# A change to a kernel

A Trainium2 kernel in raw Bass. Each change is traced through the code before it is run; then its result is given, and at the end why.

## The inputs

From the reference program:

~~~python
kernel_name = 'mk_gps_d2_gnn_r16_c71a63'
~~~

The reference program's inputs, by name, type and shape:

~~~text
x: float32 [625, 512]
src: int32 [20000]
dst: int32 [20000]
edge_weight: float32 [20000]
L0_gnn_weight: float32 [512, 512]
L0_mix_Wq: float32 [512, 512]
L0_mix_bq: float32 [512]
L0_mix_Wk: float32 [512, 512]
L0_mix_bk: float32 [512]
L0_mix_Wv: float32 [512, 512]
L0_mix_bv: float32 [512]
L0_mix_Wp: float32 [512, 512]
L0_mix_bp: float32 [512]
L0_ffn_ln1_g: float32 [512]
L0_ffn_ln1_b: float32 [512]
L0_ffn_Wq: float32 [512, 512]
L0_ffn_bq: float32 [512]
L0_ffn_Wk: float32 [512, 512]
L0_ffn_bk: float32 [512]
L0_ffn_Wv: float32 [512, 512]
L0_ffn_bv: float32 [512]
L0_ffn_Wo: float32 [512, 512]
L0_ffn_bo: float32 [512]
L0_ffn_gate_W: float32 [512, 8]
L0_ffn_gate_b: float32 [8]
L0_ffn_W1: float32 [8, 512, 2048]
L0_ffn_b1: float32 [8, 2048]
L0_ffn_W2: float32 [8, 2048, 512]
L0_ffn_b2: float32 [8, 512]
L1_gnn_Wq: float32 [2, 512, 512]
L1_gnn_bq: float32 [2, 512]
L1_gnn_Wk: float32 [2, 512, 512]
L1_gnn_Wv: float32 [2, 512, 512]
L1_gnn_Wo: float32 [2, 512, 512]
L1_gnn_bo: float32 [2, 512]
L1_gnn_W1: float32 [2, 128, 512]
L1_gnn_b1: float32 [2, 128]
L1_gnn_W2: float32 [2, 512, 128]
L1_gnn_b2: float32 [2, 512]
L1_gnn_g1: float32 [2, 512]
L1_gnn_beta1: float32 [2, 512]
L1_gnn_g2: float32 [2, 512]
L1_gnn_beta2: float32 [2, 512]
L1_gnn_ln_g: float32 [512]
L1_gnn_ln_b: float32 [512]
L1_mix_qkv_weight: float32 [1536, 512]
L1_mix_proj_weight: float32 [512, 512]
L1_mix_proj_bias: float32 [512]
L1_ffn_Wg: float32 [512, 8]
L1_ffn_W1: float32 [8, 512, 128]
L1_ffn_b1: float32 [8, 128]
L1_ffn_W2: float32 [8, 128, 512]
L1_ffn_b2: float32 [8, 512]
~~~

## The kernel

This version passes the check below. Parts that the changes do not touch are left out, as marked.

~~~python
from contextlib import ExitStack
import concourse.bass as bass
from concourse import mybir
F32 = mybir.dt.float32
BF16 = mybir.dt.bfloat16
FP16 = mybir.dt.float16
I32 = mybir.dt.int32
U32 = mybir.dt.uint32
F32R = mybir.dt.float32r
ALU = mybir.AluOpType
ACT = mybir.ActivationFunctionType
AX = mybir.AxisListType.X
N = 625
D = 512
P = 128
KC = D // P
NC = 5
NP = N // NC
# ... lines 19 to 22 left out
EX = 8
FF = 2048
FC = FF // P
# ... lines 26 to 29 left out
HD = 64
PAIRS = D // (2 * HD)
ASCALE = HD ** -0.5
HALF = [(0, 312), (312, 313)]
EVEN = [(0, 312), (312, 314)]
WIDE = [(0, 512), (512, 113)]
WMIN = 64
NO_EDGE = 1.0e30
EPS = 1e-5
COLS = {}
# ... lines 40 to 44 left out
    COLS[_name] = (_n, _w)
    _n += _w
NCOL = _n
ROWS = {n: i for i, n in enumerate(
# ... lines 49 to 63 left out
FIRST = {}
COUNT = {s: k for s, k, _ in STAGES}
# ... lines 66 to 70 left out
def build(nc, ins, out):
    ctx = ExitStack()
    with ctx:
        def sem(name):
            return ctx.enter_context(nc.semaphore(name))
        def sb(name, shape, dt=F32):
            return ctx.enter_context(nc.sbuf_tensor(name, shape, dt))
        xres = sb("xres", [NP, NC, D])
        cnt_adj = sb("cnt_adj", [NP, NC, N])
        ident = sb("ident", [P, P])
        cols = sb("cols", [P, NCOL])
        rows = sb("rows", [NP, len(ROWS), D])
        gate_b = sb("gate_b", [NP, EX])
        onesf = sb("onesf", [P, P])
# ... lines 85 to 91 left out
        small = sb("small", [P, 688])
        idx = sb("idx", [NP, NC], U32)
        bounds = sb("bounds", [1, 2, EX], I32)
        tiles = sb("tiles", [1, 3, EX], I32)
        AR = 8192 + 30901
        with nc.sbuf_tensor("one_dst", [NP, GT, 3, P], F32R) as one_dst_r, \
                nc.sbuf_tensor("one_src", [NP, GT, N + 1], F32R) as one_src_r:
            pass
        arena = sb("arena", [P, AR])
        def at(off, p, *dims):
            n = 1
            for d in dims:
                n *= d
            v = arena[0:p, off:off + n]
            if len(dims) == 2:
                return v.rearrange("p (a b) -> p a b", b=dims[1])
            if len(dims) == 3:
                return v.rearrange("p (a b c) -> p a b c", b=dims[1], c=dims[2])
            return v
        o_ring = 8192
        o_T = o_ring + 2 * KC * D
        o_N = o_T + 3 * KC * N
        o_A = o_N + 3 * NC * D
        o_M = o_A + 8500
# ... lines 116 to 124 stand in the diff
            n = 1
            for d in dims:
                n *= d
            w = n if dt in (F32, I32) else (n + 1) // 2
            v = arena[0:p, oa[0]:oa[0] + w]
            oa[0] += w
            assert oa[0] <= o_M
            if dt != F32:
                v = v.bitcast(dt)[:, 0:n]
            if len(dims) == 2:
                return v.rearrange("p (a b) -> p a b", b=dims[1])
            if len(dims) == 3:
                return v.rearrange("p (a b c) -> p a b c", b=dims[1], c=dims[2])
            return v
        srci, dsti = take(NP, ET, dt=I32), take(NP, ET, dt=I32)
        wgt = take(NP, ET)
        srcf, dstf, dstr = take(NP, ET), take(NP, ET), take(NP, NC, ET)
        wpart = take(NP, 2, ET)
        ind, ind2 = take(NP, NC, ET), take(NP, NC, ET)
        iota_src, iota_dst = take(NP, N + 1, dt=FP16), take(NP, NP + 1, dt=BF16)
        zero_bf = take(NP, P, dt=BF16)
        zero_rows_sb = take(TT, D)
# ... lines 147 to 160 stand in the diff
        mz = take(NP, 2, 8)
        Q2 = at(o_N + NC * D, P, KC, N)
        N4 = at(o_M, NP, NC, D)
        hid = at(o_A, P, N)
        GN = at(o_A + 3000, NP, NC, D)
        EW1 = [at(0, P, KC, FF), at(o_ring + 8192, P, KC, FF)]
        EW2 = [at(o_ring, P, FC, D), at(o_ring + 16384, P, FC, D)]
        o_E = o_ring + 3 * 8192
        xs = at(o_E, TT, D)
        xsT = at(o_E + 1024, P, KC, TT)
        hT = at(o_E + 1280, P, FC, TT)
        hs = at(o_E + 2304, P, FF // 2)
        ys = at(o_E + 3328, P, D // 2)
        eb2 = [at(o_E + 3584 + i * D // 2, P, D // 2) for i in range(2)]
        assert o_E + 3584 + D <= AR
        yg = at(o_N, NP, NC, D)
# ... lines 177 to 183 left out
        psum = ctx.enter_context(nc.psum_tensor("psum", [P, 8 * 512], F32))
        def bank(b, p, w, off=0):
            return psum[0:p, 512 * b + off:512 * b + off + w]
        xs_dram = nc.dram_tensor("token_rows", [(MAXT + 2) * TT, D], F32, kind="Internal").ap()
        ys_dram = nc.dram_tensor("expert_rows", [MAXT * TT, D], F32, kind="Internal").ap()
        unit_full, freed_a, freed_v = sem("unit_full"), sem("freed_a"), sem("freed_v")
        ld_edges, ld_x, ld_const = sem("ld_edges"), sem("ld_x"), sem("ld_const")
        ld_ring = [sem(f"ld_ring{i}") for i in range(2)]
        ld_ff = sem("ld_ff")
        consts = sem("consts")
        dve, actc = sem("dve"), sem("actc")
        ln_var, ln_sd, ln_out = sem("ln_var"), sem("ln_sd"), sem("ln_out")
        bn_var, bn_sd, bn_out = sem("bn_var"), sem("bn_sd"), sem("bn_out")
        range_full, range_ready, chunk_ind = sem("range_full"), sem("range_ready"), sem("chunk_ind")
        hot_ready = [sem(f"hot_ready{c}") for c in range(NC)]
        hot_free = [sem(f"hot_free{c}") for c in range(NC)]
        hot_plain = [sem(f"hot_plain{c}") for c in range(NC)]
        hot_scaled = [sem(f"hot_scaled{c}") for c in range(NC)]
        adj_full, adj_out = sem("adj_full"), sem("adj_out")
# ... lines 203 to 214 stand in the diff
        M = {n: sem(f"moe_{n}") for n in (
            "first0", "first1", "second0", "second1", "xs", "xsT", "xsTv", "h", "hs", "hT", "ha", "y", "yv",
            "st", "done")}
        p_top, pb_l = sem("p_top"), sem("pb_l")
        gl_in, gl_out = sem("gl_in"), sem("gl_out")
        h_in, h_g = sem("h_in"), sem("h_g")
        l1w, b2w = sem("l1w"), sem("b2w")
        x_done, stored = sem("x_done"), sem("stored")
        def full(eng, stage, i):
            eng.wait_ge(unit_full, FIRST[stage] + i % COUNT[stage] + 1)
        def stage_out(eng, stage, upto=None):
            last = FIRST[stage] + (COUNT[stage] if upto is None else upto) - 1
            for e, s in (("a", freed_a), ("v", freed_v)):
                if e in UNIT[FIRST[stage]:last + 1]:
                    eng.wait_ge(s, freed_count(e, last))
# ... lines 230 to 233 left out
        nbq = small[:, 600:600 + 3 * KC]
        block = ctx.enter_context(nc.Block())
        col = lambda name, i=0: cols[:, COLS[name][0] + i:COLS[name][0] + i + 1]
        row = lambda name: rows[:, ROWS[name], :]
        @block.sync
        def _(sp):
            sp.dma_start(srci, ins["src"]).then_inc(ld_edges, 16)
            sp.dma_start(dsti, ins["dst"]).then_inc(ld_edges, 16)
            sp.dma_start(wgt, ins["edge_w"]).then_inc(ld_edges, 16)
            sp.dma_start(xres[:], ins["x"]).then_inc(ld_x, 16)
            sp.dma_start(ring[0], ins["gnnW"]).then_inc(ld_ring[0], 16)
            sp.dma_start(ring[1], ins["mixWq"]).then_inc(ld_ring[1], 16)
            sp.dma_start(cols[:], ins["cols"]).then_inc(ld_const, 16)
            sp.dma_start(rows[:], ins["rows"].partition_broadcast(NP)).then_inc(ld_const, 16)
            sp.dma_start(gate_b[:], ins["gate_b"].partition_broadcast(NP)).then_inc(ld_const, 16)
            sp.dma_start(b2rows[:], ins["l1_b2"]).then_inc(ld_const, 16)
            sp.dma_start(gateW[:, 0:KC * EX], ins["gateW"]).then_inc(ld_const, 16)
            sp.dma_start(gateW1[:, 0:KC * EX], ins["gateW1"]).then_inc(ld_const, 16)
            def ring_load(n):
                full(sp, RING[n - 2][1], -1)
                sp.dma_start(ring[n % 2], ins[RING[n][0]]).then_inc(ld_ring[n % 2], 16)
# ... lines 255 to 273 stand in the diff
            def first_weights(buf, expert):
                sp.dma_start(EW1[buf], ins["moeW1"][expert]).then_inc(M[f"first{buf}"], 16)
            def second_weights(buf, expert):
                sp.dma_start(EW2[buf], ins["moeW2"][expert]).then_inc(M[f"second{buf}"], 16)
                for q in range(2):
                    sp.dma_start(eb2[buf][q * TT:(q + 1) * TT, :],
                                 ins["moe_b2"][expert, q * (D // 2):(q + 1) * (D // 2)].partition_broadcast(TT)
                                 ).then_inc(M[f"second{buf}"], 16)
            full(sp, "ao", -1)
            second_weights(0, 0)
            full(sp, "gate0", -1)
# ... lines 285 to 288 left out
            with sp.Fori(0, EX // 2 - 1) as i:
# ... lines 290 to 297 left out
            def ff_loads(l):
                sp.dma_start(ffW1[:], ins[f"ffW1_{l}"]).then_inc(ld_ff, 16)
                sp.dma_start(ffW2[:], ins[f"ffW2_{l}"]).then_inc(ld_ff, 16)
            def later_loads():
# ... lines 302 to 304 left out
                sp.dma_start(l1W1, ins["l1W1"]).then_inc(l1w, 16)
                sp.dma_start(l1W2, ins["l1W2"]).then_inc(l1w, 16)
# ... lines 307 to 321 left out
        def _(pool):
# ... lines 323 to 330 left out
            pool.memset(onesf[:], 1.0).then_inc(consts, 1)
            pool.memset(zero_bf, 0.0).then_inc(consts, 1)
            pool.memset(twos[:], 2.0).then_inc(consts, 1)
            pool.memset(ident[:], 0.0).then_inc(consts, 1)
# ... lines 335 to 350 left out
            for c in range(NC):
                full(pool, "tT", c)
                pool.tensor_tensor(N3[:, c, :], N3[:, c, :], row("ln1_g"), ALU.mult).then_inc(token_rows, 1)
            for c in range(NC):
                pool.wait_ge(token_rows, c + 1)
                pool.tensor_tensor(N3[:, c, :], N3[:, c, :], row("ln1_b"), ALU.add).then_inc(token_rows, 1)
# ... lines 357 to 369 left out
            with pool.Fori(0, total_tiles) as g:
                pool.wait_ge(M["xsT"], g + 2)
                pool.dma_start(xs, xs_dram[bass.ds((g + 2) * TT, TT), :]).then_inc(M["xs"], 16)
# ... lines 373 to 379 left out
            pool.nop().then_inc(M["done"], 1)
            for c in range(NC):
                pool.indirect_dma_start(
                    out=yg[:, c, :], out_offset=None, in_=ys_dram,
                    in_offset=bass.IndirectOffsetOnAxis(ap=idx[:, c:c + 1], axis=0)).then_inc(gathered[c], 16)
            pool.wait_ge(ln_out, 4 * NC)
            for n, name in enumerate(["ln_b", "proj_b"]):
                for c in range(NC):
                    if n:
                        pool.wait_ge(x_biased, c + 1)
                    pool.tensor_tensor(xres[:, c, :], xres[:, c, :], row(name), ALU.add).then_inc(x_biased, 1)
# ... lines 391 to 393 left out
        def _(pe):
# ... lines 395 to 497 left out
            stage_out(pe, "mk")
            stage_out(pe, "mv")
            key_values("mkv", N1, N3)
            stage_out(pe, "mq")
            stage_out(pe, "mkv")
            query_products("mo", T2, 130)
            rows_to_cols("moT", N2, lambda c: stage_out(pe, "mo", 2 * c + 2))
            stage_out(pe, "moT")
            product_rows("mp", T3, 4)
            rows_to_cols("yT", N1, lambda c: pe.wait_ge(ln_out, NC + c + 1))
# ... lines 508 to 596 stand in the diff
            stage_out(pe, "tT")
            def gates(stage, srcT, W):
                b = take_bank(stage, 0)
                for c in range(NC):
                    for k in range(KC):
                        mm = pe.matmul(bank(b, NP, WMIN, WMIN * c), srcT[:, k, c * NP:(c + 1) * NP],
# ... lines 603 to 610 left out
            for d in range(1, NC + 1):
                mm = pe.matmul(bank(b, NP, EX * (NC + 1 - d), EX * d), onesf[0:NP, 0:NP],
# ... lines 613 to 615 left out
            pe.nop().then_inc(M["y"], 1)
# ... lines 617 to 728 left out
        def _(act):
            def chunk_view(b):
                return bank(b, P, KC * NP).rearrange("p (k n) -> p k n", k=KC)
            def cols_out(stage, dst):
                for c in range(NC):
                    full(act, stage, c)
                    act.activation(dst[:, :, c * NP:(c + 1) * NP], chunk_view(unit_bank(stage, c)),
                                   ACT.Copy).then_inc(freed_a, 1)
            def rows_out(stage, dst, func=ACT.Copy):
                for c in range(NC):
                    full(act, stage, c)
                    act.activation(dst[:, c, :], bank(unit_bank(stage, c), NP, D), func).then_inc(freed_a, 1)
# ... lines 741 to 745 left out
            for c in range(NC):
                first = act.value_load(bounds[0:1, 0, c:c + 1], min_val=0, max_val=EG - 1)
                k = act.value_load(bounds[0:1, 1, c:c + 1], min_val=1, max_val=EG)
                with act.Fori(0, k) as j:
                    g = nc.s_assert_within(first + j, 0, EG - 1,
                                           skip_runtime_bounds_check_because="a chunk's groups end below EG")
                    for s in range(GT):
                        act.wait_ge(hot_plain[c], j * GT + s + 1)
                        e = bass.ds(g * GT + s, 1)
                        for v in range(2):
                            done = act.activation(one_dst_r[:, s, v, 0:NP], one_dst_r[:, s, 2, 0:NP], ACT.Copy,
                                                  scale=wpart[:, v, e])
# ... lines 758 to 760 left out
                for q in range(4):
                    o, w = HALF[q % 2]
                    dst = (Wrows if q < 2 else cnt_adj)[:, c, o:o + w]
                    act.activation(dst, bank(b0 + q, NP, w), ACT.Copy).then_inc(adj_out, 1)
            cols_out("xnT0", T1)
            rows_out("hp", N2)
# ... lines 767 to 772 stand in the diff
                act.activation(fm[0:p, 1, 0:w], fm[0:p, 0, 0:w], ACT.Exp).then_inc(fm_exp, 1)
            cols_out("moT", T3)
            deviation(1)
# ... lines 776 to 839 stand in the diff
            deviation(2)
            for c in range(NC):
                full(act, "tT", c)
                for k in range(KC):
                    i_ = act.activation(T3[:, k, c * NP:(c + 1) * NP], bank(unit_bank("tT", c), P, NP, NP * k),
                                        ACT.Identity, bias=col("ln1_b", k), scale=col("ln1_g", k))
                i_.then_inc(freed_a, 1)
            act.wait_ge(gl_in, 1)
            act.activation(small[0:NP, 240:280], small[0:NP, 160:200], ACT.Exp).then_inc(gl_out, 1)
            act.wait_ge(slots_ready, 1)
            act.activation(small[0:1, 94:95], onesf[0:1, 0:1], ACT.Gelu_apprx_tanh)
            with act.Fori(0, EX) as e:
                k = act.value_load(tiles[0:1, 0, bass.ds(e, 1)], min_val=1, max_val=KT)
                b0 = act.value_load(tiles[0:1, 1, bass.ds(e, 1)], min_val=0, max_val=MAXT - 1)
                with act.Fori(0, k) as j:
                    g = b0 + j
                    act.wait_ge(M["y"], g + 1)
                    for b in range(2):
                        act.wait_ge(M["hT"], g * 2 + b + 1)
                        for j4 in range(4):
                            for q in range(2):
                                f = q * (FC // 2) + b * 4 + j4
                                done = act.activation(hT[:, f, :], bank(2 + b, P, TT, P * j4 + TT * q),
                                                      ACT.Gelu_apprx_tanh,
                                                      bias=cols[:, bass.ds(e * FC + (COLS["moe_b1"][0] + f), 1)])
# ... lines 865 to 870 left out
            for l in range(2):
# ... lines 872 to 877 left out
                for h, (o, w) in enumerate(HALF):
                    full(act, f"ffa{l}", h)
                    act.activation(hid[:, o:o + w], bank(unit_bank(f"ffa{l}", h), P, w), ACT.Relu,
                                   bias=col(f"b1{l}")).then_inc(freed_a, 1)
# ... lines 882 to 894 left out
            act.activation(small[0:NP, 240:280], small[0:NP, 160:200], ACT.Exp).then_inc(gl_out, 1)
            for w in range(2):
                for h, (o, n) in enumerate([(0, 4 * NP), (4 * NP, NP)]):
                    full(act, "pb", 2 * w + h)
                    act.activation(PB[:, w, o:o + n], bank(unit_bank("pb", 2 * w + h), P, n), ACT.Copy).then_inc(freed_a, 1)
            for n in range(16):
                f, h = divmod(n, 2)
                w = HALF[h][1]
                for q in range(2):
                    act.wait_ge(h_in, 2 * n + q + 1)
                    act.activation(hb[:, 2 + q, 0:w], hb[:, q, 0:w], ACT.Gelu, bias=col("l1_b1", f)).then_inc(h_g, 1)
        @block.vector
        def _(ve):
            done = [0]
            def link(ins_):
                done[0] += 1
                ins_.then_inc(dve, 1)
                ve.wait_ge(dve, done[0])
            def chunk_stats(src, c):
                return ve.bn_stats(small[0:NP, 6 * c:6 * c + 6], src[:, c, :])
            def layer_norm(n, src, dst, stats=True):
# ... lines 916 to 923 left out
                ve.tensor_scalar(small[0:NP, 30:35], mv[:, :, 1], EPS, None, ALU.add).then_inc(ln_var, 1)
# ... lines 925 to 936 left out
            ve.scalar_tensor_tensor(ind2, dstr, float(NP), ind, ALU.is_lt, ALU.mult).then_inc(chunk_ind, 1)
# ... lines 938 to 960 left out
            for c in range(NC):
                first = ve.value_load(bounds[0:1, 0, c:c + 1], min_val=0, max_val=EG - 1)
                k = ve.value_load(bounds[0:1, 1, c:c + 1], min_val=1, max_val=EG)
                with ve.Fori(0, k) as j:
                    g = nc.s_assert_within(first + j, 0, EG - 1,
                                           skip_runtime_bounds_check_because="a chunk's groups end below EG")
                    for s in range(GT):
                        ve.wait_ge(hot_free[c], j * GT + s + 1)
                        e = bass.ds(g * GT + s, 1)
                        ve.tensor_scalar(one_dst_r[:, s, 2, 0:NP], iota_dst[:, 0:NP], dstr[:, c, e], None,
                                         ALU.is_equal).then_inc(hot_plain[c], 1)
                        ve.tensor_scalar(one_src_r[:, s, :], iota_src[:, :], srcf[:, e], None,
                                         ALU.is_equal).then_inc(hot_ready[c], 1)
# ... lines 974 to 979 stand in the diff
                                             ALU.max, ALU.add)
                i_.then_inc(freed_v, 1)
            ve.wait_ge(ld_const, 16 * 6)
            for n in range(8):
                m, h = divmod(n, 2)
                o, w = HALF[h]
                full(ve, "mq", n)
                b = unit_bank("mq", n)
                ve.tensor_scalar(fm[:, 0, 0:w], bank(b, P, w), col("mix_bq", m), 0.0, ALU.add, ALU.min).then_inc(fm_min, 1)
                link(ve.tensor_scalar(fm[:, 2, 0:w], bank(b, P, w), col("mix_bq", m), 1.0, ALU.add, ALU.add))
# ... lines 990 to 993 left out
            for c in range(NC):
                full(ve, "mk", c)
# ... lines 996 to 1001 left out
            for c in range(NC):
                full(ve, "mv", c)
                ve.tensor_tensor(N3[:, c, :], bank(unit_bank("mv", c), NP, D), row("mix_bv"), ALU.add).then_inc(freed_v, 1)
# ... lines 1005 to 1036 left out
            def add_rows(stage, base, dst, bias):
                for c in range(NC):
                    full(ve, stage, c)
                    i_ = ve.tensor_tensor(dst[:, c, :], bank(unit_bank(stage, c), NP, D), base[:, c, :], ALU.add)
                    if bias:
                        link(i_)
                        i_ = ve.tensor_tensor(dst[:, c, :], dst[:, c, :], row(bias), ALU.add)
                    i_.then_inc(freed_v, 1)
                    ve.wait_ge(freed_v, freed_count("v", FIRST[stage] + c))
                    i_ = chunk_stats(dst, c)
                link(i_)
            diagonal_blocks("mkv", 64, 1)
            divided("mo", 64, N2)
            add_rows("mp", xres, xres, "mix_bp")
            layer_norm(1, xres, N1, stats=False)
            for a, name in enumerate(["ffn_bq", "bq0", "bq1"]):
                ve.tensor_scalar(nbq[:, a * KC:(a + 1) * KC], cols[:, COLS[name][0]:COLS[name][0] + KC], -ASCALE,
# ... lines 1054 to 1110 stand in the diff
            lg = small[0:NP, 160:200].rearrange("p (c e) -> p c e", e=EX)
            ex = small[0:NP, 240:280].rearrange("p (c e) -> p c e", e=EX)
            one = small[0:NP, 640:680].rearrange("p (c e) -> p c e", e=EX)
            tmp = small[0:NP, 280:320].rearrange("p (c e) -> p c e", e=EX)
            mx = small[0:NP, 320:325]
            sm = small[0:NP, 325:330]
            gw = small[0:NP, 330:335]
            v5 = small[0:NP, 335:340]
            bc = lambda x: x.unsqueeze(2).to_broadcast([NP, NC, EX])
            def exp_gates(stage, n, bias):
                full(ve, stage, 0)
                v = bank(unit_bank(stage, 0), NP, NC * WMIN).rearrange("p (c e) -> p c e", e=WMIN)[:, :, 0:EX]
                if bias:
                    i_ = ve.tensor_tensor(lg, v, gate_b[:].unsqueeze(1).to_broadcast([NP, NC, EX]), ALU.add)
# ... lines 1125 to 1129 left out
                ve.tensor_tensor(lg, lg, bc(mx), ALU.subtract).then_inc(gl_in, 1)
# ... lines 1131 to 1143 left out
            ve.tensor_tensor(one, e8.unsqueeze(1).to_broadcast([NP, NC, EX]), bc(v5), ALU.is_equal).then_inc(gates_ready, 1)
# ... lines 1145 to 1166 left out
            ve.tensor_tensor(tmp, bank(b, NP, NC * EX).rearrange("p (c e) -> p c e", e=EX),
                             big.unsqueeze(1).to_broadcast([NP, NC, EX]), ALU.add).then_inc(freed_v, 1)
# ... lines 1169 to 1177 left out
            ve.nop().then_inc(M["yv"], 1)
# ... lines 1179 to 1182 left out
            with ve.Fori(0, EX // 2) as i:
                for par in range(2):
                    k = ve.value_load(tiles[0:1, 0, bass.ds(i * 2 + par, 1)], min_val=1, max_val=KT)
                    b0 = ve.value_load(tiles[0:1, 1, bass.ds(i * 2 + par, 1)], min_val=0, max_val=MAXT - 1)
                    with ve.Fori(0, k) as j:
# ... lines 1188 to 1193 left out
                        ve.wait_ge(M["st"], g * 32 + 16)
                        ve.wait_ge(M[f"second{par}"], i * 48 + 48)
                        ve.tensor_tensor(ys, bank(4, P, D // 2), eb2[par], ALU.add).then_inc(M["yv"], 1)
            for c in range(NC):
                ve.wait_ge(gathered[c], 16)
                link(ve.scalar_tensor_tensor(xres[:, c, :], yg[:, c, :], gw[:, c:c + 1], xres[:, c, :], ALU.mult, ALU.add))
# ... lines 1200 to 1207 stand in the diff
                        i_ = ve.bn_stats(small[:, 400 + 12 * m + 6 * h:406 + 12 * m + 6 * h], T2[:, m, o:o + w])
                link(i_)
                for m in range(KC):
                    i_ = ve.bn_aggr(small[:, 460 + 2 * m:462 + 2 * m], small[:, 400 + 12 * m:412 + 12 * m])
                link(i_)
                mv = small[:, 460:468].rearrange("p (m t) -> p m t", t=2)
                ve.tensor_scalar(small[:, 30:34], mv[:, :, 1], EPS, None, ALU.add).then_inc(bn_var, 1)
                ve.wait_ge(bn_sd, n + 1)
                link(ve.reciprocal(small[:, 470:474], small[:, 40:44]))
                link(ve.tensor_tensor(small[:, 474:478], small[:, 470:474], cols[:, COLS[g][0]:COLS[g][0] + 4], ALU.mult))
                link(ve.tensor_tensor(small[:, 478:482], small[:, 474:478], mv[:, :, 0], ALU.mult))
                link(ve.tensor_tensor(small[:, 482:486], cols[:, COLS[beta][0]:COLS[beta][0] + 4], small[:, 478:482],
                                      ALU.subtract))
                for m in range(KC):
                    i_ = ve.tensor_scalar(T2[:, m, :], T2[:, m, :], small[:, 474 + m:475 + m], small[:, 482 + m:483 + m],
                                          ALU.mult, ALU.add)
                    i_.then_inc(bn_out, 1)
                ve.wait_ge(bn_out, 4 * (n + 1))
            def add_cols(stage, base, bias):
                for n in range(8):
# ... lines 1228 to 1230 left out
                    ve.scalar_tensor_tensor(T2[:, m, o:o + w], bank(unit_bank(stage, n), P, w), col(bias, m),
                                            base[:, m, o:o + w], ALU.add, ALU.add).then_inc(freed_v, 1)
# ... lines 1233 to 1264 left out
            for w in range(2):
                ve.tensor_copy(pbl[:, w, :, :], pr[:, :, w].unsqueeze(2).to_broadcast([NP, NC, P])).then_inc(pb_l, 1)
            stage_out(ve, "pb")
            for n in range(16):
# ... lines 1269 to 1273 left out
                for q in range(2):
                    ve.tensor_tensor(hb[:, q, 0:w], bank(b, P, w), PB[:, q, o:o + w], ALU.mult).then_inc(h_in, 1)
                ve.wait_ge(h_g, 2 * n + 2)
                ve.tensor_tensor(h1T[:, f, o:o + w], hb[:, 2, 0:w], hb[:, 3, 0:w], ALU.add).then_inc(freed_v, 1)
                ve.wait_ge(freed_v, freed_count("v", FIRST[stage] + u))
            for c in range(NC):
                full(ve, "o1", c)
                ve.tensor_tensor(xres[:, c, :], bank(unit_bank("o1", c), NP, D), xres[:, c, :], ALU.add).then_inc(x_done, 1)
def kernel(**inputs):
# ... lines 1283 to 1326 left out
    ins = {k[3:]: nc.dram_tensor(k, v.shape, mybir.dt.from_np(v.dtype), kind="ExternalInput").ap()
# ... lines 1328 to 1332 left out
~~~

## The check

Each version is built for the chip and then run in the instruction-level simulator with its race detector on. The run must end, and the outputs must be finite and agree with the reference within bounds. A version can fail by a data race, a semaphore race, a deadlock, NaN or inf, wrong values, a read of memory that it has not written, or a refusal by the build. The simulator fills memory that was never written with NaN and refuses most reads of bytes that still belong to an earlier tile.

## Change 1, to the kernel above

~~~diff
--- before.py
+++ after.py
@@ -116,9 +116,8 @@
         ring = [at(o_ring + i * KC * D, P, KC, D) for i in range(2)]
         T1, T2, T3 = [at(o_T + i * KC * N, P, KC, N) for i in range(3)]
         N1, N2, N3 = [at(o_N + i * NC * D, NP, NC, D) for i in range(3)]
-        maskb = at(o_M, NP, NC, N)
+        Wrows = at(o_M, NP, NC, N)
         assert o_M + NC * N <= AR
-        Wrows = maskb
         WT = at(o_T + KC * N, NP, NC, N)
         oa = [o_A]
         def take(p, *dims, dt=F32):
@@ -147,14 +146,19 @@
         iota_g = take(1, 2, EG)
         g_cnt, g_a, g_b = [take(1, NC, EG) for i in range(3)]
         g_lo, g_hi, g_n = [take(1, NC) for i in range(3)]
+        aw = at(AR - 3 * KC * P, P, 3, KC * P).rearrange("p w (k n) -> p w k n", n=P)
         oa[0] = o_A
-        aw = take(P, 3, KC, P)
-        qt, kt = take(P, N), take(P, N)
-        vv = take(NP, NC, P)
-        Pr = take(NP, 2, N)
-        diag = take(NP, 4, NP)
-        inv_rows = take(P, NP)
-        PT = take(NP, 2 * NC, 2 * NP)
+        qt = [at(o_A + i * N, P, N) for i in range(2)]
+        kt = [at(o_A + (2 + i) * N, P, N) for i in range(2)]
+        o_v = o_A + 4 * N
+        vv = [at(o_v + i * NC * P, NP, NC, P) for i in range(2)]
+        o_s = o_v + 2 * NC * P
+        Sx = [[at(o_s + (2 * u + h) * N, NP, N) for h in range(2)] for u in range(3)]
+        o_p = o_s + 6 * N
+        PT = at(o_p, NP, 2 * NC, 2 * NP)
+        assert o_p + 4 * NC * NP <= AR - 3 * KC * P
+        lnc = [at(o_M + i * N, NP, N) for i in range(2)]
+        zero_col = ident[0:NP, P - 1:P]
         oa[0] = o_A
         fm = take(P, 4, D)
         bd = take(P, KC, 132)
@@ -203,12 +207,12 @@
         fm_min, fm_exp = sem("fm_min"), sem("fm_exp")
         bd_zero = sem("bd_zero")
         token_rows, x_biased = sem("token_rows"), sem("x_biased")
-        mask_ready, nbq_ready = sem("mask_ready"), sem("nbq_ready")
+        mask_max, mask_ln, nbq_ready = sem("mask_max"), sem("mask_ln"), sem("nbq_ready")
         A = []
         for a in range(3):
             A.append({n: sem(f"att{a}_{n}") for n in (
-                "wqk", "wv", "q", "k", "v", "qc", "kc", "vc", "score", "max", "exp", "sum", "prob", "pT", "pTc",
-                "bc", "bcc", "av", "ctx")})
+                "wq", "wk", "wv", "proj", "qk", "vc", "tail", "score", "max", "exp", "sum", "prob", "pT", "pTc",
+                "av", "ctx")})
         gates_ready, slots_ready, scattered, zero_rows = (
             sem("gates_ready"), sem("slots_ready"), sem("scattered"), sem("zero_rows"))
         gathered = [sem(f"gathered{c}") for c in range(NC)]
@@ -255,19 +259,22 @@
             def attention_loads(a, name, between=lambda: None):
                 s = A[a]
                 def load(i):
-                    sp.dma_start(aw[:, 0:2], ins[name][i][:, 0:2]).then_inc(s["wqk"], 16)
+                    if i:
+                        sp.wait_ge(s["proj"], 6 * (i - 1) + 4)
+                    sp.dma_start(aw[:, 0:1], ins[name][i][:, 0:1]).then_inc(s["wq"], 16)
+                    sp.dma_start(aw[:, 1:2], ins[name][i][:, 1:2]).then_inc(s["wk"], 16)
+                    if i:
+                        sp.wait_ge(s["proj"], 6 * (i - 1) + 6)
                     sp.dma_start(aw[:, 2:3], ins[name][i][:, 2:3]).then_inc(s["wv"], 16)
                 load(0)
                 between()
-                with sp.Fori(0, PAIRS - 1) as i:
-                    sp.wait_ge(s["k"], i + 1)
-                    sp.wait_ge(s["v"], i + 1)
-                    load(i + 1)
+                for i in range(1, PAIRS):
+                    load(i)
             sp.wait_ge(adj_full, NC)
             sp.dma_start(EW1[0], ins["moeW1"][0]).then_inc(M["first0"], 16)
             for n in range(2, 6):
                 ring_load(n)
-            stage_out(sp, "yT")
+            full(sp, "WT", -1)
             sp.wait_ge(zero_rows, 16 * (2 * MAXT + 1))
             sp.wait_ge(M["st"], 16)
             attention_loads(0, "att0")
@@ -508,89 +515,94 @@
             stage_out(pe, "yT")
             def attention(a, srcT):
                 s = A[a]
-                pe.nop().then_inc(s["ctx"], 1)
-                def projection(w, i):
-                    for h, (o, n) in enumerate(WIDE):
+                def projection(i, n):
+                    b = 6 + n % 2
+                    if n < 2:
+                        if i:
+                            pe.wait_ge(s["vc"], 2 * (i - 1) + n + 1)
+                    else:
+                        pe.wait_ge(s["qk"], 4 * i + n - 1)
+                    if n == 0:
+                        pe.wait_ge(s["wq"], 16 * (i + 1))
+                    elif n == 1:
+                        pe.wait_ge(s["wk"], 16 * (i + 1))
+                    elif n == 4:
+                        pe.wait_ge(s["wv"], 16 * (i + 1))
+                    if n < 4:
+                        w = 0 if n in (0, 3) else 1
+                        o, width = HALF[n // 2]
                         for k in range(KC):
-                            mm = pe.matmul(bank(2 * w + h, P, n), aw[:, w, k, :], srcT[:, k, o:o + n],
+                            mm = pe.matmul(bank(b, P, width), aw[:, w, k, :], srcT[:, k, o:o + width],
                                            start=(k == 0), stop=(k == KC - 1))
-                    mm.then_inc(s["qk"[w]], 1)
-                def scores(i, t):
-                    c, hh = divmod(t, 2)
-                    if t < 2:
-                        pe.wait_ge(s["qc"], i + 1)
-                        pe.wait_ge(s["kc"], i + 1)
                     else:
-                        pe.wait_ge(s["exp"], i * 10 + t - 1)
-                    for h, (o, n) in enumerate(WIDE):
-                        mm = pe.matmul(bank(2 * (t % 2) + h, NP, n), qt[hh * HD:(hh + 1) * HD, c * NP:(c + 1) * NP],
-                                       kt[hh * HD:(hh + 1) * HD, o:o + n], start=True, stop=True)
+                        for j, c in enumerate(range(3) if n == 4 else range(3, 5)):
+                            for k in range(KC):
+                                mm = pe.matmul(bank(b, NP, P, P * j), srcT[:, k, c * NP:(c + 1) * NP], aw[:, 2, k, :],
+                                               start=(k == 0), stop=(k == KC - 1))
+                    mm.then_inc(s["proj"], 1)
+                def scores(u):
+                    i, c = divmod(u, NC)
+                    q, k = qt[i % 2], kt[i % 2]
+                    if c == 0:
+                        pe.wait_ge(s["qk"], 4 * i + 3)
+                    elif c == 2:
+                        pe.wait_ge(s["qk"], 4 * i + 4)
+                    if u:
+                        pe.wait_ge(s["max"], 2 * u)
+                    for h, at_, o, n in ((0, 512, 512, N - 512), (1, 1024, N - 512, 512),
+                                         (0, 0, 0, 512), (1, 1536 - N, 0, N - 512)):
+                        if at_ == 1536 - N:
+                            pe.wait_ge(s["tail"], u + 1)
+                        mm = pe.matmul(psum[0:NP, at_:at_ + n], q[h * HD:(h + 1) * HD, c * NP:(c + 1) * NP],
+                                       k[h * HD:(h + 1) * HD, o:o + n], start=True, stop=True)
+                        if at_ == 512:
+                            mm.then_inc(s["tail"], 1)
                     mm.then_inc(s["score"], 1)
-                def values(i):
-                    pe.wait_ge(s["wv"], i * 16 + 16)
-                    for c in range(NC):
-                        for k in range(KC):
-                            mm = pe.matmul(bank(4, NP, P, P * c), srcT[:, k, c * NP:(c + 1) * NP], aw[:, 2, k, :],
-                                           start=(k == 0), stop=(k == KC - 1))
-                    mm.then_inc(s["v"], 1)
-                def turned(i, t):
-                    c, hh = divmod(t, 2)
-                    if a:
-                        pe.wait_ge(s["sum"], i * 20 + 2 * t + 1)
-                    else:
-                        pe.wait_ge(s["exp"], i * 10 + t + 1)
-                    if t == 0:
-                        pe.wait_ge(s["vc"], i + 1)
-                    elif hh == 0:
-                        pe.wait_ge(s["pTc"], i * 15 + 3 * c)
-                    if hh or t == 0:
-                        pe.wait_ge(s["bcc"], i * 5 + c + 1)
+                def turned(u):
+                    for h in range(2):
+                        pe.wait_ge(s["prob"], 2 * u + h + 1)
+                        if u:
+                            pe.wait_ge(s["pTc"], 3 * (u - 1) + h + 1)
+                        for j in range(4):
+                            mm = pe.transpose(bank(3 + h, NP, NP, NP * j), Sx[u % 3][h][:, j * NP:(j + 1) * NP],
+                                              ident[0:NP, 0:NP])
+                        mm.then_inc(s["pT"], 1)
+                    if u:
+                        pe.wait_ge(s["pTc"], 3 * u)
+                        pe.wait_ge(s["ctx"], u)
+                    for h in range(2):
+                        mm = pe.transpose(bank(5, NP, NP, NP * h), Sx[u % 3][h][:, 4 * NP:N], ident[0:NP, 0:NP])
+                    mm.then_inc(s["pT"], 1)
+                def context(u):
+                    i, c = divmod(u, NC)
+                    pe.wait_ge(s["pTc"], 3 * u + 3)
+                    if c == 0:
+                        pe.wait_ge(s["vc"], 2 * i + 2)
                     for j in range(NC):
-                        b, o = (4 + hh, NP * j) if j < 4 else (6, NP * hh)
-                        mm = pe.transpose(bank(b, NP, NP, o), Pr[:, t % 2, j * NP:(j + 1) * NP], ident[0:NP, 0:NP])
-                    mm.then_inc(s["pT"], 1)
-                def context(i, c):
-                    pe.wait_ge(s["pTc"], i * 15 + 3 * c + 3)
-                    pe.wait_ge(s["prob"], i * 10 + 2 * c + 2)
-                    for hh in range(2):
-                        mm = pe.matmul(psum[hh * HD:(hh + 1) * HD, 6 * 512 + 256:6 * 512 + 256 + NP],
-                                       onesf[0:NP, 0:HD], diag[:, (2 * c + hh) % 4, :], start=True, stop=True)
-                    mm.then_inc(s["bc"], 1)
-                    pe.wait_ge(s["ctx"], i * 5 + c + 1)
-                    for j in range(NC):
-                        for hh in range(2):
-                            mm = pe.matmul(psum[hh * HD:(hh + 1) * HD, 7 * 512:7 * 512 + NP],
-                                           vv[:, j, hh * HD:(hh + 1) * HD],
-                                           PT[:, c % 2 * NC + j, hh * NP:(hh + 1) * NP],
+                        for h in range(2):
+                            mm = pe.matmul(psum[h * HD:(h + 1) * HD, 5 * 512 + 256:5 * 512 + 256 + NP],
+                                           vv[i % 2][:, j, h * HD:(h + 1) * HD],
+                                           PT[:, u % 2 * NC + j, h * NP:(h + 1) * NP],
                                            start=(j == 0), stop=(j == NC - 1))
                     mm.then_inc(s["av"], 1)
-                def pair(i, last):
-                    for t in range(10):
-                        scores(i, t)
-                        if t == 1:
-                            values(i)
-                        if t >= 2:
-                            turned(i, t - 2)
-                        if t >= 4 and t % 2 == 0:
-                            context(i, t // 2 - 2)
-                    if not last:
-                        pe.wait_ge(s["wqk"], i * 16 + 32)
-                        pe.wait_ge(s["exp"], i * 10 + 9)
-                        projection(0, i + 1)
-                    turned(i, 8)
-                    context(i, 3)
-                    turned(i, 9)
-                    if not last:
-                        pe.wait_ge(s["exp"], i * 10 + 10)
-                        projection(1, i + 1)
-                    context(i, 4)
-                pe.wait_ge(s["wqk"], 16)
-                projection(0, 0)
-                projection(1, 0)
-                with pe.Fori(0, PAIRS - 1) as i:
-                    pair(i, False)
-                pair(PAIRS - 1, True)
-                pe.wait_ge(s["ctx"], 5 * PAIRS + 1)
+                for n in range(4):
+                    projection(0, n)
+                scores(0)
+                projection(0, 4)
+                scores(1)
+                projection(0, 5)
+                for u in range(PAIRS * NC):
+                    i, c = divmod(u, NC)
+                    if u + 2 < PAIRS * NC:
+                        scores(u + 2)
+                    if i + 1 < PAIRS:
+                        for n in ((0, 1), (2,), (3,), (4,), (5,))[c]:
+                            projection(i + 1, n)
+                    if u:
+                        context(u - 1)
+                    turned(u)
+                context(PAIRS * NC - 1)
+                pe.wait_ge(s["ctx"], PAIRS * NC)
             attention(0, T1)
             product_rows("ao", T2, 5)
             rows_to_cols("tT", N3, lambda c: pe.wait_ge(ln_out, 2 * NC + c + 1))
@@ -767,6 +779,9 @@
             for s in range(NC):
                 full(act, "WT", 2 * s)
                 act.activation(WT[:, s, 0:4 * NP], bank(unit_bank("WT", 2 * s), NP, 4 * NP), ACT.Copy).then_inc(freed_a, 1)
+            for c in range(NC):
+                act.wait_ge(mask_max, c + 1)
+                act.activation(lnc[c % 2], lnc[c % 2], ACT.Ln).then_inc(mask_ln, 1)
             for n in range(8 + NC):
                 act.wait_ge(fm_min, n + 1)
                 p, w = (P, HALF[n % 2][1]) if n < 8 else (NP, D)
@@ -776,64 +791,48 @@
             cols_out("yT", T1)
             def attention(a, bk):
                 s = A[a]
-                def queries(i):
-                    act.wait_ge(s["q"], i + 1)
-                    act.activation(qt, psum[:, 0:N], ACT.Identity, bias=nbq[:, bass.ds(i + a * KC, 1)],
-                                   scale=-ASCALE).then_inc(s["qc"], 1)
-                def keys(i):
-                    act.wait_ge(s["k"], i + 1)
-                    if bk:
-                        act.activation(kt, psum[:, 1024:1024 + N], ACT.Identity,
-                                       bias=cols[:, bass.ds(i + COLS[bk][0], 1)]).then_inc(s["kc"], 1)
+                def projected(i, n):
+                    act.wait_ge(s["proj"], 6 * i + n + 1)
+                    o, w = HALF[n // 2]
+                    src = bank(6 + n % 2, P, w)
+                    if n in (0, 3):
+                        act.activation(qt[i % 2][:, o:o + w], src, ACT.Identity, bias=nbq[:, i + a * KC:i + a * KC + 1],
+                                       scale=-ASCALE).then_inc(s["qk"], 1)
+                    elif bk:
+                        act.activation(kt[i % 2][:, o:o + w], src, ACT.Identity, bias=col(bk, i)).then_inc(s["qk"], 1)
                     else:
-                        act.activation(kt, psum[:, 1024:1024 + N], ACT.Copy).then_inc(s["kc"], 1)
-                def exponentials(i, t):
-                    act.wait_ge(s["max"], i * 10 + t + 1)
-                    if t >= 2:
-                        act.wait_ge(s["pT"], i * 10 + t - 1)
-                    sc = psum[0:NP, 1024 * (t % 2):1024 * (t % 2) + N]
-                    nmax = small[0:NP, 80 + t:81 + t]
-                    act.activation(Pr[:, t % 2, :], sc, ACT.Exp, bias=nmax, scale=-1.0,
-                                   accum_out=None if a else small[0:NP, 120 + t:121 + t]).then_inc(s["exp"], 1)
-                def turned_out(i, t):
-                    c, hh = divmod(t, 2)
-                    act.wait_ge(s["pT"], i * 10 + t + 1)
-                    if hh == 0:
-                        if c >= 2:
-                            act.wait_ge(s["av"], i * 5 + c - 1)
-                        else:
-                            act.wait_ge(s["ctx"], i * 5 + 1)
-                    act.activation(PT[:, c % 2 * NC:c % 2 * NC + 4, hh * NP:(hh + 1) * NP],
-                                   bank(4 + hh, NP, 4 * NP).rearrange("p (j n) -> p j n", j=4),
-                                   ACT.Copy).then_inc(s["pTc"], 1)
-                    if hh:
-                        act.activation(PT[:, c % 2 * NC + 4, :], bank(6, NP, 2 * NP), ACT.Copy).then_inc(s["pTc"], 1)
-                def inverses_out(i, c):
-                    act.wait_ge(s["bc"], i * 5 + c + 1)
-                    act.wait_ge(s["ctx"], i * 5 + c + 1)
-                    act.activation(inv_rows, bank(6, P, NP, 256), ACT.Copy).then_inc(s["bcc"], 1)
-                def pair(i, last):
-                    for t in range(10):
-                        if t >= 2:
-                            turned_out(i, t - 2)
-                        exponentials(i, t)
-                        if t >= 4 and t % 2 == 0:
-                            inverses_out(i, t // 2 - 2)
-                    if not last:
-                        queries(i + 1)
-                    turned_out(i, 8)
-                    inverses_out(i, 3)
-                    turned_out(i, 9)
-                    if not last:
-                        keys(i + 1)
-                    inverses_out(i, 4)
-                act.nop().then_inc(s["bcc"], 1)
+                        act.activation(kt[i % 2][:, o:o + w], src, ACT.Copy).then_inc(s["qk"], 1)
+                def exponentials(u):
+                    for h in range(2):
+                        act.wait_ge(s["max"], 2 * u + h + 1)
+                        n = 2 * (u % 3) + h
+                        act.activation(Sx[u % 3][h], Sx[u % 3][h], ACT.Exp, bias=small[0:NP, 80 + n:81 + n], scale=-1.0,
+                                       accum_out=small[0:NP, 120 + n:121 + n]).then_inc(s["exp"], 1)
+                def turned_out(u):
+                    if u >= 2:
+                        act.wait_ge(s["av"], u - 1)
+                    for h in range(2):
+                        act.wait_ge(s["pT"], 3 * u + h + 1)
+                        act.activation(PT[:, u % 2 * NC:u % 2 * NC + 4, h * NP:(h + 1) * NP],
+                                       bank(3 + h, NP, 4 * NP).rearrange("p (j n) -> p j n", j=4),
+                                       ACT.Copy).then_inc(s["pTc"], 1)
+                    act.wait_ge(s["pT"], 3 * u + 3)
+                    act.activation(PT[:, u % 2 * NC + 4, :], bank(5, NP, 2 * NP), ACT.Copy).then_inc(s["pTc"], 1)
                 act.activation(small[0:1, 95 + a:96 + a], onesf[0:1, 0:1], ACT.Exp)
-                queries(0)
-                keys(0)
-                with act.Fori(0, PAIRS - 1) as i:
-                    pair(i, False)
-                pair(PAIRS - 1, True)
+                for n in range(4):
+                    projected(0, n)
+                exponentials(0)
+                exponentials(1)
+                for u in range(PAIRS * NC):
+                    i, c = divmod(u, NC)
+                    if u:
+                        turned_out(u - 1)
+                    if u + 2 < PAIRS * NC:
+                        exponentials(u + 2)
+                    if i + 1 < PAIRS:
+                        for n in ((0, 1), (2,), (3,), (), ())[c]:
+                            projected(i + 1, n)
+                turned_out(PAIRS * NC - 1)
             act.wait_ge(ld_const, 16 * 6)
             act.wait_ge(nbq_ready, 3)
             attention(0, "ffn_bk")
@@ -974,6 +973,15 @@
             for s in range(NC):
                 full(ve, "WT", 2 * s + 1)
                 ve.tensor_copy(WT[:, s, 4 * NP:N], bank(unit_bank("WT", 2 * s + 1), NP, NP)).then_inc(freed_v, 1)
+            def mask_count(c):
+                ve.tensor_scalar(lnc[c % 2], cnt_adj[:, c, :], 1.0, None, ALU.max).then_inc(mask_max, 1)
+            mask_count(0)
+            for c in range(NC):
+                if c + 1 < NC:
+                    mask_count(c + 1)
+                link(ve.tensor_scalar(cnt_adj[:, c, :], cnt_adj[:, c, :], 0.5, NO_EDGE, ALU.is_lt, ALU.mult))
+                ve.wait_ge(mask_ln, c + 1)
+                link(ve.tensor_tensor(cnt_adj[:, c, :], cnt_adj[:, c, :], lnc[c % 2], ALU.subtract))
             for c in range(NC):
                 full(ve, "agg", c)
                 i_ = ve.scalar_tensor_tensor(xres[:, c, :], bank(unit_bank("agg", c), NP, D), 0.0, xres[:, c, :],
@@ -1054,57 +1062,56 @@
                                  None, ALU.mult).then_inc(nbq_ready, 1)
             def attention(a, bv, dst):
                 s = A[a]
-                def values(i):
-                    ve.wait_ge(s["v"], i + 1)
-                    for c, w in ((0, 4), (4, 1)):
-                        src_ = bank(4 + c // 4, NP, P * w).rearrange("p (c d) -> p c d", d=P)
-                        if bv:
-                            b_ = rows[:, ROWS[bv], bass.ds(i * P, P)].unsqueeze(1).to_broadcast([NP, w, P])
-                            i_ = ve.tensor_tensor(vv[:, c:c + w, :], src_, b_, ALU.add)
-                        else:
-                            i_ = ve.tensor_copy(vv[:, c:c + w, :], src_)
-                    i_.then_inc(s["vc"], 1)
-                def largest(i, t):
-                    ve.wait_ge(s["score"], i * 10 + t + 1)
-                    sc = psum[0:NP, 1024 * (t % 2):1024 * (t % 2) + N]
-                    if a:
-                        ve.memset(small[0:1, 90 + t:91 + t], 0.0)
-                        ve.tensor_tensor_reduce(sc, sc, maskb[:, t // 2, :], 1.0, 3.0e38, ALU.add, ALU.min,
-                                                small[0:NP, 80 + t:81 + t]).then_inc(s["max"], 1)
+                def values(i, n):
+                    ve.wait_ge(s["proj"], 6 * i + n + 1)
+                    c, w = (0, 3) if n == 4 else (3, 2)
+                    src_ = bank(6 + n % 2, NP, P * w).rearrange("p (c d) -> p c d", d=P)
+                    if bv:
+                        b_ = rows[:, ROWS[bv], i * P:(i + 1) * P].unsqueeze(1).to_broadcast([NP, w, P])
+                        ve.tensor_tensor(vv[i % 2][:, c:c + w, :], src_, b_, ALU.add).then_inc(s["vc"], 1)
                     else:
-                        ve.tensor_reduce(small[0:NP, 80 + t:81 + t], sc, AX, ALU.min).then_inc(s["max"], 1)
-                def sums(i, t):
-                    total = small[0:NP, 120 + t:121 + t]
-                    inv = small[0:NP, 140 + t:141 + t]
-                    n = 2 if a else 1
-                    ve.wait_ge(s["exp"], i * 10 + t + 1)
-                    if a:
-                        ve.tensor_tensor_reduce(Pr[:, t % 2, :], Pr[:, t % 2, :], cnt_adj[:, t // 2, :], 1.0, 1e-16,
-                                                ALU.mult, ALU.add, total).then_inc(s["sum"], 1)
-                        ve.wait_ge(s["sum"], i * 20 + 2 * t + 1)
+                        ve.tensor_copy(vv[i % 2][:, c:c + w, :], src_).then_inc(s["vc"], 1)
+                def largest(u):
+                    ve.wait_ge(s["score"], u + 1)
+                    if u >= 3:
+                        ve.wait_ge(s["pT"], 3 * (u - 2))
+                    for h, o in ((0, 0), (1, 1536 - N)):
+                        n = 2 * (u % 3) + h
+                        mask = cnt_adj[:, u % NC, :] if a else zero_col.to_broadcast([NP, N])
+                        ve.tensor_tensor_reduce(Sx[u % 3][h], psum[0:NP, o:o + N], mask, 1.0, NO_EDGE / 10, ALU.add,
+                                                ALU.min, small[0:NP, 80 + n:81 + n]).then_inc(s["max"], 1)
+                def scaled(u):
+                    n = 2 * (u % 3)
+                    total, inv = small[0:NP, 120 + n:122 + n], small[0:NP, 140 + n:142 + n]
+                    ve.wait_ge(s["exp"], 2 * u + 2)
+                    ve.tensor_scalar(total, total, 1.0e-16, None, ALU.add).then_inc(s["sum"], 1)
+                    ve.wait_ge(s["sum"], 2 * u + 1)
                     ve.reciprocal(inv, total).then_inc(s["sum"], 1)
-                    ve.wait_ge(s["sum"], i * (10 * n) + n * (t + 1))
-                    if t >= 4:
-                        ve.wait_ge(s["av"], i * 5 + t // 2 - 1)
-                    ve.tensor_scalar(diag[:, t % 4, :], ident[0:NP, 0:NP], inv, None,
-                                     ALU.mult).then_inc(s["prob"], 1)
-                def context_out(i, c):
-                    ve.wait_ge(s["av"], i * 5 + c + 1)
-                    ve.wait_ge(s["bcc"], i * 5 + c + 2)
-                    ve.tensor_tensor(dst[:, bass.ds(i, 1), c * NP:(c + 1) * NP], bank(7, P, NP).unsqueeze(1),
-                                     inv_rows.unsqueeze(1), ALU.mult).then_inc(s["ctx"], 1)
-                with ve.Fori(0, PAIRS) as i:
-                    for t in range(11):
-                        if t < 10:
-                            largest(i, t)
-                        if t >= 1:
-                            sums(i, t - 1)
-                        if t == 1:
-                            values(i)
-                        if t >= 5 and t % 2:
-                            context_out(i, t // 2 - 2)
-                    context_out(i, 3)
-                    context_out(i, 4)
+                    ve.wait_ge(s["sum"], 2 * u + 2)
+                    for h in range(2):
+                        ve.tensor_scalar(Sx[u % 3][h], Sx[u % 3][h], inv[:, h:h + 1], None,
+                                         ALU.mult).then_inc(s["prob"], 1)
+                def context_out(u):
+                    i, c = divmod(u, NC)
+                    ve.wait_ge(s["av"], u + 1)
+                    ve.tensor_copy(dst[:, i, c * NP:(c + 1) * NP],
+                                   psum[:, 5 * 512 + 256:5 * 512 + 256 + NP]).then_inc(s["ctx"], 1)
+                largest(0)
+                values(0, 4)
+                largest(1)
+                values(0, 5)
+                scaled(0)
+                for u in range(PAIRS * NC):
+                    i, c = divmod(u, NC)
+                    if u + 1 < PAIRS * NC:
+                        scaled(u + 1)
+                    if u + 2 < PAIRS * NC:
+                        largest(u + 2)
+                    if i + 1 < PAIRS and c >= 3:
+                        values(i + 1, c + 1)
+                    if u:
+                        context_out(u - 1)
+                context_out(PAIRS * NC - 1)
             attention(0, "ffn_bv", T2)
             add_rows("ao", N1, N2, "ffn_bo")
             layer_norm(2, N2, N3, stats=False)
@@ -1200,8 +1207,6 @@
                 i_ = chunk_stats(xres, c)
             link(i_)
             layer_norm(3, xres, N2, stats=False)
-            ve.tensor_scalar(maskb, cnt_adj[:], 0.5, NO_EDGE, ALU.is_lt, ALU.mult).then_inc(mask_ready, 1)
-            ve.wait_ge(mask_ready, 1)
             def batch_norm(n, g, beta):
                 for m in range(KC):
                     for h, (o, w) in enumerate(HALF):
~~~

### Trace

1. The diff, hunk by hunk.
   - Arena: `maskb` goes and `Wrows` takes its name. `aw` moves to `AR - 3*KC*P`. `qt`, `kt` and `vv` are doubled, `Sx` is three deep, and `PT`, `lnc` and `zero_col` are placed.
   - Semaphores: `mask_max` and `mask_ln` replace `mask_ready`; the set `A` is renamed.
   - SP: the weight load splits into `wq`, `wk`, `wv`, and its guard changes from `stage_out(sp,"yT")` to `full(sp,"WT",-1)`.
   - PE: attention is unrolled over 20 units. Scores use banks 0-2, transposes 3-5, context bank 5 at 256, projections 6/7.
   - ACT: five `Ln` are added, and attention is rewritten.
   - DVE: the mask is folded into `cnt_adj` before `agg`, attention is rewritten, and the late `maskb` write is removed.

2. Arena sums in words. o_T=12288, o_N=19788, o_A=27468, o_M=35968, AR=39093. `qt`/`kt` end at 29968, `vv` at 31248, `Sx` at 34998, `PT` (10*250) at 37498. `aw` starts at 39093-1536=37557. The assert compares 37498 with 37557 and holds. `lnc` ends at 37218. The arena itself does not grow.

3. Does `aw` land on live `Wrows`? Both cover 37557..39093. `full(sp,"WT",-1)` waits for the last WT unit, and PE matmuls complete in program order, so every transpose of `Wrows` has finished. `take` asserts `oa[0] <= o_M`, so the mix buffers stay below. `N4` spans 35968..38528; its uses are in lines left out. It overlaps `eb2[0]` (36352), loaded after `ao`, so it cannot be live through the experts; a use between WT and `ao` cannot be read from the printed lines.

4. Does `PT` meet `eb2` or `ys`? `second_weights(0,0)` waits `full(sp,"ao",-1)`, which PE reaches only after `pe.wait_ge(s["ctx"], PAIRS*NC)`. Attention 1 follows the gathered rows on DVE. No overlap in time is visible.

5. Mask phase. `mask_count(0)` writes `lnc[0]` after DVE waited for WT unit 9, so `Wrows` under it is dead. Trip c=0: `mask_count(1)`, in-place is_lt/mult with `link`, `mask_ln`>=1, subtract with `link`. Trip c=1: `mask_count(2)` rewrites `lnc[0]`; its reader was linked, and ACT's Ln(0) finished by `mask_ln`>=1. Trip c=4 makes no new count. ACT waits for `mask_max` c+1 up to 5, which DVE reaches. The `cnt_adj` copies precede the xnT0, hp and WT copies on ACT, a strict FIFO; PE's own waits there are left out, but hp needs the xnT0 copies that ACT issues after them.

6. Arithmetic. `cnt_adj` becomes 1e30 where there is no edge, else -ln(cnt). The scores carry -ASCALE, so exp(min - (x - ln cnt)) gives cnt*exp(s), shifted. A row with no edge has x near 1e30 and min = 1e29 from `NO_EDGE / 10`; the exponent is about -9e29, giving 0, and the sum becomes 1e-16, whose reciprocal is finite. The old form also gave zero there. For a=0 the mask is `ident` column 127 on rows 0..124, which is zero.

7. Score layout. Head 0: 0..511 and 512..624. Head 1: at 911 (k 0..112) and 1024 (k 113..624). DVE reads 0..624 and 911..1535, which matches. Bank 1 holds both tails, written from row tiles 0 and 64. The Trainium skill's PSUM page warns that different row tiles may not write one bank together. `if at_ == 1536 - N: pe.wait_ge(s["tail"], u + 1)` waits for the at_=512 matmul's own increment, so they are apart. The second start flag clears bits, not data, and nothing accumulates. Unit u+1 first waits `max` >= 2(u+1), so both reads of unit u are over.

8. Projections. n=0,3 use w=0 and n=1,2 use w=1; ACT agrees with `n in (0, 3)`. Scores c=0 wait for qk 4i+3: first q half and both k halves. Chunks 0,1 end at column 250, below 312; chunk 2 waits for 4i+4. Bank 6 goes n=0,2,4 and bank 7 n=1,3,5. n=4 waits qk 4i+3 (n=2 read) and n=5 waits 4i+4. The next pair's n=0,1 wait vc 2i+1 and 2i+2 of the previous pair. The weights: SP waits proj 6(i-1)+4 for q and k, and +6 for v, with one DMA in flight per semaphore.

9. Ring reuse. `Sx[u%3]` at u=3: DVE waits pT>=3, meaning turned(0) is complete; u=19 waits 51, meaning turned(16). The `small` columns 80+n and 120+n follow the same wait, because exp(u) waits for max(u). `PT` at u=2 waits av>=1, that is context(0). `qt[0]` for pair 2 is written after projection(2,0), issued at u=5 after scores(7), so scores 0..4 are past. `vv[0]` for pair 2 is written after projection(2,4) at u=8, behind context(6). The DVE read-after-write on totals and inverses is covered by `sum` 2u+1 and 2u+2.

10. Bank 5. turned(u) waits pTc 3u and ctx u before its last two transposes. context(u) waits pTc 3u+3, so ACT's read is over. DVE's `context_out(u)` waits av u+1. Thus PE, ACT and DVE alternate. The two context groups lie in quadrants 0,1 and 2,3, so one start flag does not clear the other. Banks 3/4 wait pTc 3(u-1)+h+1, which matches ACT's order h0, h1, tail.

11. Could this cycle? u=0: scores(2) needs max 4, from largest(1); projection(1,0/1) need vc 1 and 2; turned(0) needs scaled(0), after exp 2. u=1: scores(3) needs max 6; projection(1,2) needs qk 5, given by ACT at its u=0; context(0) needs pTc 3, ACT's first act at u=1; turned(1)'s tail needs ctx 1. DVE reaches that after scaled(2) (exp 6) and largest(3) (score 4, pT 3), all already issued. u=3: scores(5) needs qk 7, from ACT at u=1; projection(1,4) needs qk 7. u=4: projection(1,5) needs qk 8, from ACT at u=2. context(5) at u=6 needs vc 4, from DVE at u=4. The last trips only drop work, and ctx ends at 20. No cycle is found.

12. Does the early start threaten `zero_rows_sb` or `fm`? SP still waits for `zero_rows` before the `wq` load. PE has passed `stage_out(pe,"yT")`, which follows LN1 on DVE and hence all use of `fm` and `bd`, before projection(0,0) lets ACT write `qt`.

13. Operands. `tensor_tensor_reduce` has one PSUM input and one SBUF input, writing fp32 SBUF. The transposes and copies are fp32. GpSimd touches nothing new. `A` holds 16 names per layer, fewer than the former 19, so the semaphore total falls.

14. Weighing. No certain fault appears. What remains unseen is any use of `N4` before `ao`, and hidden lines that might name an old semaphore. The riskiest new access is the pair of row tiles in bank 1, closed by the `tail` wait; next is bank 5, shared by three engines and closed by `pTc` and `ctx`. The forecast is that the version passes.

Verdict before the run: it passes the check (chance of passing: 84 in 100).

### Result

The version passed the check. It also gave the right result on a Trainium2 chip.

## Why change 1 passed

A near version failed with a data race:

~~~text
PsumBankConflict: PSUM bank conflict (core 0): PE WRITE(psum) and the earlier PE WRITE(psum) both use PSUM bank 1, partitions 0-31, and nothing orders them: the earlier instruction is PE instruction #1397 and engine PE is only synchronized with PE instructions through #1392. PSUM collision: two Tensor Engine matmuls from different row tiles (stationary operands at SBUF partitions 0 and 64, tiling mode 64x128) write the same PSUM bank quadrant (partitions 0-124 and 0-124) without ordering. The PE array runs different row tiles of one tiling mode concurrently; on trn2 this is NRT error 1004 (PSUM_COLLISION) at 4 or more fp32 columns per matmul and silently wrong sums at 1-2 columns.
[cut]
~~~

From that version to this one:

~~~diff
--- before.py
+++ after.py
@@ -212,5 +212,5 @@
         for a in range(3):
             A.append({n: sem(f"att{a}_{n}") for n in (
-                "wq", "wk", "wv", "proj", "qk", "vc", "score", "max", "exp", "sum", "prob", "pT", "pTc",
+                "wq", "wk", "wv", "proj", "qk", "vc", "tail", "score", "max", "exp", "sum", "prob", "pT", "pTc",
                 "av", "ctx")})
         gates_ready, slots_ready, scattered, zero_rows = (
@@ -552,6 +552,10 @@
                     for h, at_, o, n in ((0, 512, 512, N - 512), (1, 1024, N - 512, 512),
                                          (0, 0, 0, 512), (1, 1536 - N, 0, N - 512)):
+                        if at_ == 1536 - N:
+                            pe.wait_ge(s["tail"], u + 1)
                         mm = pe.matmul(psum[0:NP, at_:at_ + n], q[h * HD:(h + 1) * HD, c * NP:(c + 1) * NP],
                                        k[h * HD:(h + 1) * HD, o:o + n], start=True, stop=True)
+                        if at_ == 512:
+                            mm.then_inc(s["tail"], 1)
                     mm.then_inc(s["score"], 1)
                 def turned(u):
~~~

The easiest place to break is PSUM bank 1 in `scores`. Each unit writes it twice: head 0 at columns 512..624 with operands starting at partition 0, and head 1 at 911..1023 (1536 - 625 = 911) with operands starting at partition 64. These are different row tiles on the same quadrants. The deciding rule is on the Trainium skill's PSUM page and in the message: such writes may not overlap, and TensorE queue order alone does not separate them.

`pe.wait_ge(s["tail"], u + 1)` before the 911 write, met only by the at_=512 matmul's own `mm.then_inc(s["tail"], 1)`, keeps them apart. Across units, `pe.wait_ge(s["max"], 2 * u)` comes after DVE's reads, which follow `score`.

The near version lacked only this semaphore, wait and increment. Its message names bank 1, stationary operands at partitions 0 and 64, and PE instruction #1397 with PE synchronized only through #1392. The pair is at_=512 and at_=911 of one unit: in `scores` banks 0 and 2 each hold one head, the `max` wait already separates the units, and the added wait orders exactly these two writes. Other buffers are guarded too: `Sx` by `pT` 3(u-2), `PT` by `av` u-1, bank 5 by `pTc` and `ctx`.

The trace in hindsight. The forecast was right. Step 7 decided it: it located both tails in bank 1, named the row tiles 0 and 64, and closed the pair with the `tail` wait, which is the line the near version lacked. The recount agrees: `PT` ends at 37498 below 37557, `lnc` at 37218, the last `Sx` reuse waits 51, and 16 names replace 19. Step 3 left a use of `N4` between WT and `ao` open, and step 14 left hidden lines naming an old semaphore open; the pass settles both for the checker. Steps 3, 4, 5 and 12 lean partly on left-out lines.

To carry over. When a change packs matmul outputs more tightly in PSUM, list every bank quadrant that receives writes of one tiling mode whose stationary operands start at different partitions, and require between them a wait that implies the earlier matmul's completion, such as one on its own increment, or an explicit drain.
